# A change to a kernel

A Trainium2 kernel in raw Bass. Each change is traced through the code before it is run; then its result is given, and at the end why.

## The inputs

The reference program's inputs, by name, type and shape:

~~~text
L0_attn_x: float32 [8, 1024, 256]
L0_attn_phase: float32 [4, 256]
L0_attn_Wq: float32 [256, 1024]
L0_attn_bq: float32 [1024]
L0_attn_Wk: float32 [256, 1024]
L0_attn_bk: float32 [1024]
L0_attn_Wv: float32 [256, 1024]
L0_attn_bv: float32 [1024]
L0_attn_Wo: float32 [1024, 256]
L0_attn_bo: float32 [256]
L0_ffn_router_w: float32 [8, 256]
L0_ffn_router_b: float32 [8]
L0_ffn_temperature: float32 [1]
L0_ffn_wg: float32 [8, 256, 512]
L0_ffn_wp: float32 [8, 256, 512]
L0_ffn_wo: float32 [8, 512, 256]
~~~

## The kernel

This version passes the check below. Parts that the changes do not touch are left out, as marked.

~~~python
from contextlib import ExitStack
import concourse.bass as bass
from concourse import mybir
F32 = mybir.dt.float32
F32R = mybir.dt.float32r
I32 = mybir.dt.int32
ALU = mybir.AluOpType
ACT = mybir.ActivationFunctionType
AX = mybir.AxisListType
NB, S, D, H = 8, 1024, 256, 4
E, F = 8, 512
N = NB * S
NT = N // 128
NQ = NT // 4
NM = 2 * NT + E - 1
NW = NM + NM % 2
ITERS = 3
QE = 4
class Chain:
    def __init__(self, eng, sem):
        self.eng, self.sem, self.n = eng, sem, 0
    def __call__(self, ins):
        self.n += 1
        ins.then_inc(self.sem, 1)
        self.eng.wait_ge(self.sem, self.n)
def program(nc, x, phase, Wq, bq, Wk, bk, Wv, bv, Wo, bo, rw, rb, temp, wg, wp, wo, out):
    ctx = ExitStack()
    def sb(name, shape, dt=F32):
        return ctx.enter_context(nc.sbuf_tensor(name, shape, dt))
    def sem(name):
        return ctx.enter_context(nc.semaphore(name))
    with ctx:
        xf = x.rearrange("b s d -> (b s) d")
        of = out.rearrange("b s d -> (b s) d")
        xn_d = nc.dram_tensor("xn_d", [N, D], F32).ap()
        s_d = nc.dram_tensor("s_d", [N, D], F32).ap()
        u_d = nc.dram_tensor("u_d", [N, H * D], F32).ap()
        y_d = nc.dram_tensor("y_d", [2 * N + NM * 128, D], F32).ap()
        m_d = nc.dram_tensor("m_d", [128, 8192], F32).ap()
        brow_d = nc.dram_tensor("brow_d", [32, 128], F32).ap()
        WM = sb("WM", [128, 24576])
        X = WM[:, 0:NT * D].rearrange("p (n d) -> p n d", d=D)
        M_s = WM[:, 16384:24576].rearrange("p (k n) -> p k n", k=2)
        with nc.sbuf_tensor("OH", [128, 2048 + 16 * NW], F32R) as OH:
            pass
        AUX = sb("AUX", [128, 8192])
# ... lines 47 to 51 left out
        WH = sb("WH", [128, 2, 2048], F32R)
        WL = sb("WL", [128, 2, 2048], F32R)
        BR = sb("BR", [128, D])
        QT = WM[:, 0:16384].rearrange("p (x c n) -> p x c n", x=4, c=2)
        XB = sb("XB", [128, 4, D])
        XH = sb("XH", [128, 2, 512], F32R)
        XL = sb("XL", [128, 2, 512], F32R)
        XTJ = sb("XTJ", [128, 2, 4, 128])
        UN = sb("UN", [128, 3, 512])
        US = sb("US", [128, 3, 4, D])
        TM = sb("TM", [128, 512])
        AB = sb("AB", [128, 2, 512])
        AT = sb("AT", [128, 2, 128])
        AC = sb("AC", [128, 2, 128])
        AH = sb("AH", [128, 16])
        RO = AUX[:, 4496:5008].rearrange("p (a d) -> p a d", a=2)
        RO4 = AUX[:, 0:1024].rearrange("p (a d) -> p a d", d=D)
        XG = AUX[:, 0:512].rearrange("p (a d) -> p a d", a=2)
        XGT = AUX[:, 512:1024].rearrange("p (a k n) -> p a k n", a=2, k=2)
        GR = AUX[:, 1024:1536]
        HS = AUX[:, 1536:2560].rearrange("p (a f) -> p a f", a=2)
        HT = AB[:, :, :].rearrange("p a (c n) -> p a c n", c=4)
        YS = AUX[:, 2560:3072].rearrange("p (a d) -> p a d", a=2)
# ... lines 75 to 108 left out
        GP = sb("GP", [128, 4, 2, NQ])
        ioe_i = UN[:, 0, 128:136].bitcast(I32)
        ioe = sb("ioe", [128, E])
        rwT = big[0][:, 0:64].rearrange("p (k e) -> p k e", k=2)
        rwN, vecN = big[4][0:8, 0:256], big[3][0:32, 0:128]
        rb_b = sb("rb_b", [128, E])
# ... lines 115 to 117 left out
        SS = sb("SS", [128, 2, 16])
        SE = sb("SE", [128, 2, 16])
        SA = sb("SA", [128, 4, 16])
# ... lines 121 to 125 left out
        RT = AB
        RS = TM[:, :].rearrange("p (a n) -> p a n", a=2)
        ps = [ctx.enter_context(nc.psum_tensor(f"ps{i}", [128, 512], F32)) for i in range(8)]
        pXT, pS, pD = ps[3], ps[4:6], ps[7]
        def bank(g):
            q, c = divmod(g, 24)
            if c < 16:
                return ((0, 1, 2, 4, 5) if q <= QE else (0, 1, 2, 6, 7))[c % 5]
            return (c - 15) % 3
# ... lines 135 to 138 left out
        def pM(n):
            return ps[6][:, 256 * (n % 2):256 * (n % 2) + 256] if n < 4 * QE else ps[6 + n % 2][:, 0:256]
        bT, bH, bP, bG = ps[4:8]
        mb = ps[0], ps[1], ps[2], ps[4], ps[5]
        mG, mP, mX, mH, mY = ps[0:2], ps[2:4], ps[4], ps[5], ps[6:8]
        s_wv, s_wo, s_qk, s_vl, s_vt, s_sm = (sem(n) for n in ("s_wv", "s_wo", "s_qk", "s_vl", "s_vt", "s_sm"))
        s_x = [sem(f"s_x{i}") for i in range(NQ)]
# ... lines 146 to 152 left out
        s_var, s_sd, s_xn, s_xv = sem("s_var"), sem("s_sd"), sem("s_xn"), sem("s_xv")
        s_ln, s_rm, s_re, s_r = sem("s_ln"), sem("s_rm"), sem("s_re"), sem("s_r")
        s_rt, s_rtc, s_sc, s_rw0, s_rwl = (sem(n) for n in ("s_rt", "s_rtc", "s_sc", "s_rw0", "s_rwl"))
        s_sv, s_sa, s_sp = sem("s_sv"), sem("s_sa"), sem("s_sp")
# ... lines 157 to 188 left out
        def ro(n):
            return RO[:, n % 2, :] if n < 4 * QE else RO4[:, n % 4, :]
        def cs(q):
            if q < NQ - 1:
                return cY1, cY2, cN, cX
            return [M_s[:, i // 2, 2048 * (i % 2):2048 * (i % 2) + 1024].rearrange("p (i d) -> p i d", d=D)
                    for i in range(4)]
        def blk(ap, q):
            return ap[512 * q:512 * q + 512, :].rearrange("(i p) d -> p i d", p=128)
        def rows(ap, q):
            v = ap[S * (q // 2):S * (q // 2) + S, :].rearrange("(h z i r) d -> z h r i d", h=H, z=2, i=4)
            return v[q % 2]
        def halves(q):
            h = 2 * (q % 2)
            v = xn_d[S * (q // 2):S * (q // 2) + S, :].rearrange("(z p h) d -> p h z d", z=2, h=H)
            return v[:, h:h + 2, :, :]
# ... lines 205 to 207 left out
        def _(e):
# ... lines 209 to 226 left out
            def load_xb(q):
                e.wait_ge(s_x[q], 48)
                e.wait_ge(s_xt, 2 * q)
                for a in range(2):
                    e.dma_start(XB[:, 2 * a:2 * a + 2, :], halves(q)[:, a, :, :]).then_inc(s_xb, 16)
# ... lines 232 to 235 left out
            def write_u(q, c):
                w = 8 * q + c
                j = c // 2
                e.wait_ge(s_ca, 24 * q + 16 + c + 1)
                e.dma_start(u_out[q, j, :, 512 * (c % 2):512 * (c % 2) + 512], UN[:, w % 3, :]).then_inc(s_uw[w % 3], 16)
            def load_u(n):
                w = 8 * (n // 4) + 8
                for i in range(3):
                    e.wait_ge(s_uw[i], 16 * ((w - i + 2) // 3))
                if n >= 3:
                    e.wait_ge(s_mx, n - 2)
                e.dma_start(US[:, n % 3, :, :], u_in[n]).then_inc(s_us[n % 3], 16)
            def store_r(n):
                if n < 4 * QE:
                    e.wait_ge(s_pm, n + 1)
                    e.dma_start(s_d[128 * n:128 * n + 128, :], ro(n)).then_inc(s_rs[n % 2], 16)
            def store_c(q):
                e.wait_ge(s_ro, 4 * (q - QE) + 4)
                for h in range(H):
                    e.dma_start(rows(of, q)[h], cs(q)[3][h:128:4]).then_inc(s_o, 16)
            def load_c(q):
                y1, y2, xn, xx = cs(q)
                e.dma_start(y1, blk(y_d, q)).then_inc(s_cl, 16)
                e.dma_start(y2, blk(y_d[N:2 * N, :], q)).then_inc(s_cl, 16)
                e.dma_start(xn, blk(xn_d, q)).then_inc(s_cl, 16)
                if QE < q < NQ - 1:
                    e.wait_ge(s_o, 64 * (q - QE))
                for h in range(H):
                    e.dma_start(xx[h:128:4], rows(xf, q)[h]).then_inc(s_cl, 16)
            def load_e(k):
                if k:
                    e.wait_ge(s_es, 64 * k)
                e.dma_start(cE1, blk(y_d, k)).then_inc(s_e1, 16)
                e.dma_start(cE2, blk(y_d[N:2 * N, :], k)).then_inc(s_e1, 16)
                e.dma_start(cE3, blk(xn_d, k)).then_inc(s_e1, 16)
            def reload_e(k):
                e.wait_ge(s_eg, k + 1)
                e.dma_start(cE1, blk(s_d, k)).then_inc(s_e2, 16)
                for h in range(H):
                    e.dma_start(cE3[h:128:4], rows(xf, k)[h]).then_inc(s_e2, 16)
            def store_e(k):
                e.wait_ge(s_eo, k + 1)
                for h in range(H):
                    e.dma_start(rows(of, k)[h], cE3[h:128:4]).then_inc(s_es, 16)
            def results(q, q1):
                for n in range(4 * q - 4, 4 * q):
                    if n % 4 == 0:
                        load_u(n + 3)
                    store_r(n)
                    if q == QE == q1 and n % 4 == 1:
                        e.wait_ge(s_s, 4 * QE)
                        for x in range(E):
# ... lines 288 to 292 left out
            def segment(q0, q1):
                for q in range(q0, q1):
# ... lines 295 to 298 left out
                    for c in range(8):
                        write_u(q, c)
                        if q > q0:
                            if c == 3:
                                load_u(4 * q - 1)
                            elif c in (5, 7):
                                store_r(4 * q - 4 + (c - 5) // 2)
                    for i in range(3):
                        if i == 1 and q > q0:
                            store_r(4 * q - 2)
                        load_u(4 * q + i)
# ... lines 310 to 345 left out
        def _(e):
# ... lines 347 to 379 left out
            def marks(n):
                for k in range(2):
                    j = 2 * n + k
                    if j % 4 == 3:
                        continue
                    if j >= 16:
                        e.wait_ge(s_od, j - 15)
                    e.tensor_scalar(rank1h[:, j % 16, :], ior_f, slot_p[:, k, n:n + 1], mark[:, k, n:n + 1],
                                    ALU.is_equal, ALU.mult).then_inc(s_oa, 1)
# ... lines 389 to 391 left out
            for n in range(NT):
                marks(n)
                if n == 20:
                    xtj(2)
                    ch(e.iota(dum_i, [[1, NM]], base=2 * N + 256, channel_multiplier=NM))
                    e.tensor_copy(dum, dum_i).then_inc(s_dum, 1)
                elif n == 54:
                    xtj(3)
            e.wait_ge(s_gi, 1)
            for q in range(NQ):
                e.wait_ge(s_x[q], 48)
            for m in range(NM + 5):
                if m < NM:
                    if m >= 2:
                        e.wait_ge(s_gt, m - 1)
                    e.indirect_dma_start(XG[:, m % 2, :], None, xn_d,
                                         bass.IndirectOffsetOnAxis(gidx[:, m:m + 1], 0)).then_inc(s_g[m % 2], 16)
                if m >= 5:
                    e.wait_ge(s_ye, m - 4)
                    e.indirect_dma_start(y_d, bass.IndirectOffsetOnAxis(toks[:, m - 5:m - 4], 0),
                                         YS[:, (m - 5) % 2, :], None).then_inc(s_y[(m - 5) % 2], 16)
            def total(q):
                if q < QE:
                    e.wait_ge(s_e1, 48 * q + 48)
                    y1, y2, xn = cE1, cE2, cE3
                else:
                    e.wait_ge(s_cl, 112 * (q - QE + 1))
                    y1, y2, xn, _ = cs(q)
                for i in range(4):
                    for k, y in enumerate((y1, y2)):
                        ins = e.tensor_tensor(y[:, i, :], y[:, i, :], GP[:, i, k, q, None].broadcast_to([128, D]),
                                              ALU.mult)
                ch(ins)
                for i in range(4):
                    ins = e.tensor_tensor(y1[:, i, :], y1[:, i, :], y2[:, i, :], ALU.add)
                ch(ins)
                for i in range(4):
                    ins = e.tensor_tensor(y1[:, i, :], y1[:, i, :], xn[:, i, :], ALU.add)
                ins.then_inc(s_et if q < QE else s_ct, 1)
            def result(n):
                r, i = ro(n), n % 4
                _, y2, _, xx = cs(n // 4)
                e.wait_ge(s_pm, n + 1)
                e.wait_ge(s_cg, n // 4 - QE + 1)
                ch(e.tensor_tensor(r, r, y2[:, i, :], ALU.mult))
                e.tensor_tensor(xx[:, i, :], r, xx[:, i, :], ALU.add).then_inc(s_ro, 1)
            def finish(q):
                for n in range(4 * q, 4 * q + 4):
                    result(n)
            e.wait_ge(s_gp, 2)
            for q in range(QE, NQ + 1):
                if q < NQ:
                    xtj(q)
                if q > QE:
                    total(q - 1)
                if q in host:
                    total(host[q])
                if q > QE:
                    finish(q - 1)
        @block.scalar
        def _(e):
            ch = Chain(e, s_ac)
            e.dma_start(rwN, rw).then_inc(s_vl, 16)
            e.dma_start(vecN[0:8, :], phase.rearrange("h (c p) -> (h c) p", p=128)).then_inc(s_vl, 16)
            for i, v in enumerate((bq, bk, bv)):
                e.dma_start(vecN[8 * i + 8:8 * i + 16, :], v.rearrange("(c p) -> c p", p=128)).then_inc(s_vl, 16)
            e.dma_start(rb_b[:, :], rb.partition_broadcast(128)).then_inc(s_sm, 16)
            e.dma_start(tmp_b[:, 0:1], temp.partition_broadcast(128)).then_inc(s_sm, 16)
            e.dma_start(bo_b[:, :], bo.partition_broadcast(128)).then_inc(s_sm, 16)
            def deviation(g):
                e.wait_ge(s_var, g + 1)
                v = tA[:, 8 * g:8 * g + 8]
                e.activation(v, v, ACT.Sqrt, bias=eps[:, 0:1]).then_inc(s_sd, 1)
            def routed(i):
                e.wait_ge(s_rt, i + 1)
                if i >= 2:
                    e.wait_ge(s_rm, i - 1)
                e.activation(RT[:, i % 2, 0:512], (bT, bH)[i % 2][:, :], ACT.Copy).then_inc(s_rtc, 1)
            e.wait_ge(s_const, 3)
            deviation(0)
            for i in range(NT // 2):
                g = i // 4
                if i % 4 == 0:
                    e.wait_ge(s_ln, g + 1)
                elif i % 4 == 2 and g < 7:
                    deviation(g + 1)
                for n in (2 * i, 2 * i + 1)[:2 - i % 2]:
                    e.activation(X[:, n, :], X[:, n, :], ACT.Identity, bias=nmr[:, n:n + 1],
                                 scale=rstd[:, n:n + 1]).then_inc(s_xn, 1)
                if i:
                    routed(i - 1)
            routed(NT // 2 - 1)
            e.wait_ge(s_sinv, 1)
            e.activation(trig[:, 1, :], php[:, 1, :], ACT.Sin)
            e.activation(trig[:, 0, :], php[:, 2, :], ACT.Sin).then_inc(s_sina, 1)
            def xt(q, k):
                e.wait_ge(s_xt, 2 * q + k + 1)
                if q:
                    e.wait_ge(s_ch, 24 * q - 8)
                    e.wait_ge(s_xtj, 2 * q)
                e.activation(XH[:, k, :], pXT[:, :], ACT.Copy).then_inc(s_xtc, 1)
            xt(0, 0)
            for k in range(4):
                e.wait_ge(s_wvt, k + 1)
                e.activation(WvT[:, 2 * k:2 * k + 2, :].rearrange("p c n -> p (c n)"), ps[k % 3][:, :],
                             ACT.Copy).then_inc(s_wvtc, 1)
            sc, t, ex = big[0], big[1], big[2]
            side = {}
            def sink(it, k):
                o, i, f = ((ex, t, ACT.Exp), (sm[2], sm[1], ACT.Ln),
                           (ex, t, ACT.Exp), (sm[2], bP[:, 128:192], ACT.Ln))[k]
                if k == 3:
                    e.wait_ge(s_sp, 3 * it + 3)
                else:
                    e.wait_ge(s_sv, 6 * it + (1, 2, 5)[k])
                e.activation(o, i, f).then_inc(s_sa, 1)
            def sink_end():
                e.wait_ge(s_sv, 6 * ITERS + 1)
                e.activation(ex, sc, ACT.Exp).then_inc(s_sa, 1)
            fold = {0: (0, 1), 3: (0, 2), 6: (0, 3), 8: (1, 0), 10: (1, 1), 14: (1, 2), 16: (1, 3)}
            for c, a in {1: (2, 0), 3: (2, 1), 12: (2, 2), 17: (2, 3)}.items():
                side[c] = lambda a=a: sink(*a)
            side[18] = sink_end
            sink(0, 0)
            xt(0, 1)
            for j in range(18):
                e.wait_ge(s_m, j + 1)
                if j < 16:
                    k, g, jp = j // 8, j // 2 % 4, j % 2
                    if j == 8:
                        e.wait_ge(s_wsp, 4)
                    e.activation(M_s[:, k, :].rearrange("p (j g o) -> p j g o", j=4, g=4)[:, 2 * jp:2 * jp + 2, g, :],
                                 mb[j % 5][:, :].rearrange("p (j o) -> p j o", j=2), ACT.Copy).then_inc(s_mc, 1)
                else:
                    jp = j - 16
                    e.activation(c4[:, 512 * jp:512 * jp + 512], mb[j % 5][0:4, :], ACT.Copy).then_inc(s_mc, 1)
                if j in fold:
                    sink(*fold[j])
            def silu(q):
                if q < QE:
                    e.wait_ge(s_et, q + 1)
                    e.activation(cE2, cE1, ACT.Silu).then_inc(s_eg, 1)
                else:
                    e.wait_ge(s_ct, q - QE + 1)
                    y1, y2, _, _ = cs(q)
                    e.activation(y2, y1, ACT.Silu).then_inc(s_cg, 1)
            def segment(q0, q1):
                if q0 == 0:
                    for q in range(NQ):
                        e.wait_ge(s_x[q], 48)
                for q in range(q0, q1):
                    for c in range(24):
                        e.wait_ge(s_ch, 24 * q + c + 1)
                        b = ps[bank(24 * q + c)][:, :]
                        if c < 16:
                            x, i = c // 8, c % 8
                            e.activation(QT[:, 2 * x, i % 2, :].rearrange("p (t h) -> p t h", h=H)[:, :, i // 2], b,
                                         ACT.Identity, bias=bcs[:, x, 0, i:i + 1],
                                         scale=trig[:, 0, i:i + 1]).then_inc(s_ca, 1)
                        else:
                            w = 8 * q + c - 16
                            if w >= 3:
                                e.wait_ge(s_uw[w % 3], 16 * (w // 3))
                            e.activation(UN[:, w % 3, :], b, ACT.Copy).then_inc(s_ca, 1)
                        if 24 * q + c in side:
                            side[24 * q + c]()
                        if q > QE and c == 18:
                            silu(q - 1)
                        if q + 1 < q1 and c in (17, 20):
                            xt(q + 1, c // 20)
                    for i in range(4):
                        n = 4 * q + i
                        e.wait_ge(s_sub, n + 1)
                        e.activation(SE[:, n % 2, :], SS[:, n % 2, :], ACT.Exp, scale=1.0 / 16).then_inc(s_exp, 1)
                        if i == 1 and q in host:
                            silu(host[q])
                if q1 == NQ:
                    silu(NQ - 1)
            e.wait_ge(s_trig, 1)
            segment(0, QE)
            def gt(m):
                e.wait_ge(s_gt, m + 1)
                if m >= 2:
                    e.wait_ge(s_u, m - 1)
                e.activation(XGT[:, m % 2, :, :].rearrange("p k n -> p (k n)"), mX[:, 0:256],
                             ACT.Copy).then_inc(s_gtc, 1)
            def relu(m):
                e.wait_ge(s_u, m + 1)
                if m >= 1:
                    e.wait_ge(s_h, m)
                e.activation(GR[:, :], mG[m % 2][:, :], ACT.Relu).then_inc(s_gr, 1)
            def ht(m):
                e.wait_ge(s_ht, m + 1)
                if m >= 2:
                    e.wait_ge(s_dn, m - 1)
                e.activation(HT[:, m % 2, :, :].rearrange("p c n -> p (c n)"), mH[:, :], ACT.Copy).then_inc(s_htc, 1)
            def ye(m):
                e.wait_ge(s_dn, m + 1)
                if m >= 2:
                    e.wait_ge(s_y[m % 2], 16 * (m // 2))
                e.activation(YS[:, m % 2, :], mY[m % 2][:, 0:256], ACT.Copy).then_inc(s_ye, 1)
            gt(0)
            for m in range(NM + 2):
                if m < NM:
                    relu(m)
                if m + 1 < NM:
                    gt(m + 1)
                if 1 <= m <= NM:
                    ht(m - 1)
                if m >= NM:
                    xt(QE, m - NM)
                if m >= 2:
                    ye(m - 2)
            segment(QE, NQ)
        @block.tensor
        def _(e):
            e.wait_ge(s_const, 1)
            e.wait_ge(s_vl, 80)
            e.transpose(bP[:, 0:32], vecN, ident[0:32, 0:32])
            for k in range(2):
                mm = e.transpose(bP[:, 32 + 8 * k:40 + 8 * k], rwN[:, 128 * k:128 * k + 128], ident[0:8, 0:8])
            mm.then_inc(s_vt, 1)
            def turned():
                e.wait_ge(s_wv, 16)
                for i in range(4):
                    if i >= 3:
                        e.wait_ge(s_wvtc, i - 2)
                    for c in range(2):
                        for k in range(2):
                            col = 128 * (2 * i + c)
                            mm = e.transpose(ps[i % 3][:, 256 * c + 128 * k:256 * c + 128 * k + 128],
                                             Wv_s[:, k, col:col + 128], ident[:, :])
                    mm.then_inc(s_wvt, 1)
            def rt(i):
                if i >= 2:
                    e.wait_ge(s_rtc, i - 1)
                e.wait_ge(s_xn, 2 * i + 2 - (i + 1) // 2)
                if i % 2:
                    e.wait_ge(s_xv, (i + 1) // 2)
                for n in range(2):
                    for k in range(2):
                        mm = e.transpose((bT, bH)[i % 2][:, 256 * k + 128 * n:256 * k + 128 * n + 128],
                                         X[:, 2 * i + n, 128 * k:128 * k + 128], ident[:, :])
                mm.then_inc(s_rt, 1)
            def rmm(i):
                e.wait_ge(s_rtc, i + 1)
                g, a = i // 4, 32 * (i % 4)
                if a == 0 and g >= 3:
                    e.wait_ge(s_re, g - 2)
                for k in range(2):
                    mm = e.matmul(ps[g % 3][a:a + 32, 0:256], rwT[:, k, :], RT[:, i % 2, 256 * k:256 * k + 256],
                                  start=(k == 0), stop=(k == 1))
                mm.then_inc(s_rm, 1)
            def back(g):
                e.wait_ge(s_re, g + 1)
                if g >= 2:
                    e.wait_ge(s_sc, g - 1)
                for n in range(2):
                    mm = e.transpose((bP, bG)[g % 2][:, 128 * n:128 * n + 128], RS[:, g % 2, 128 * n:128 * n + 128], ident[:, :])
                mm.then_inc(s_r, 1)
            for i in range(NT // 2 + 1):
                if i < NT // 2:
                    rt(i)
                if i == 1:
                    e.wait_ge(s_rwl, 2)
                if i >= 1:
                    rmm(i - 1)
                if i >= 6 and i % 4 == 2:
                    back(i // 4 - 1)
            back(7)
            e.wait_ge(s_const, 3)
            side = {}
            def sink(it, k):
                e.wait_ge(s_sv, 6 * it + (3, 4, 6)[k])
                if k == 0:
                    mm = e.transpose(bP[0:64, 0:128], sm[3], ident[:, :])
                elif k == 1:
                    mm = e.matmul(bP[:, 256:320], ones[0:64, :], sm[5][0:64, :], start=True, stop=True)
                else:
                    mm = e.matmul(bP[:, 128:192], ones[:, :], sm[6], start=True, stop=True)
                mm.then_inc(s_sp, 1)
            def sink_end():
                e.wait_ge(s_sv, 6 * ITERS + 2)
                e.matmul(bG[:, :], upper, big[5], start=True, stop=True)
                e.matmul(bP[:, :], ones[:, :], big[5], start=True, stop=True).then_inc(s_sp, 1)
            fold = {3: (0, 0), 4: (0, 1), 7: (0, 2), 13: (1, 0), 14: (1, 1), 17: (1, 2)}
            for c, a in {9: (2, 0), 12: (2, 1), 17: (2, 2)}.items():
                side[c] = lambda a=a: sink(*a)
            side[24 + 1] = sink_end
            def xt(q, k):
                n = 2 * q + k
                if q and k == 0:
                    e.wait_ge(s_xb, 32 * q)
                if n:
                    e.wait_ge(s_xtd, n)
                src = XB if q else X
                for i in range(4):
                    mm = e.transpose(pXT[:, 128 * i:128 * i + 128], src[:, i, 128 * k:128 * k + 128], ident[:, :])
                mm.then_inc(s_xt, 1)
            xt(0, 0)
            turned()
            xt(0, 1)
            e.wait_ge(s_wvtc, 4)
            e.wait_ge(s_wo, 32)
            for j in range(18):
                if j >= 5:
                    e.wait_ge(s_mc, j - 4)
                jp = j % 2
                wo_r = Wo_s[jp].rearrange("p (j c) o -> p c j o", c=2)
                for c in range(2):
                    if j < 16:
                        k, g = j // 8, j // 2 % 4
                        mm = e.matmul(mb[j % 5][:, :], WvT[:, 2 * g + c, 128 * k:128 * k + 128], wo_r[:, c, :, :],
                                      start=(c == 0), stop=(c == 1))
                    else:
                        mm = e.matmul(mb[j % 5][0:4, :], bvT[:, c:8:2], wo_r[:, c, :, :],
                                      start=(c == 0), stop=(c == 1))
                mm.then_inc(s_m, 1)
                if j in fold:
                    sink(*fold[j])
            def ring(n):
                o = prior[n]
                if o is not None:
                    e.wait_ge(s_ca, o + 1)
                    e.wait_ge(s_cd, 16 * (o // 24) + min(o % 24 + 1, 16))
                if bank(n) >= 6:
                    e.wait_ge(s_pm, 4 * (n // 24) - 4)
                elif bank(n) >= 4 and n >= 24:
                    e.wait_ge(s_sm1, 4 * (n // 24))
                return ps[bank(n)]
            def scores(n):
                if n >= 2:
                    e.wait_ge(s_sm1, n - 1)
                for c in range(4):
                    col = 128 * (4 * (n % 4) + c)
                    for x in range(2):
                        for h in range(2):
                            mm = e.matmul(pS[n % 2][:, 128 * c:128 * c + 128], QT[:, x, h, col:col + 128],
                                          QT[:, 2 + x, h, col:col + 128], start=(x == h == 0), stop=(x == h == 1))
                mm.then_inc(s_s, 1)
            def mix(n):
                e.wait_ge(s_atc, n + 1)
                e.wait_ge(s_ub, n + 1)
                if n == 0:
                    e.wait_ge(s_disp, 1)
                else:
                    e.wait_ge(s_pm, n if n <= 4 * QE else n - 1)
                for c in range(4):
                    mm = e.matmul(pM(n)[32 * c:32 * c + 32, :],
                                  AT[:, n % 2, 32 * c:32 * c + 32], US[:, n % 3, c, :], start=True, stop=True)
                mm.then_inc(s_mx, 1)
            def place(js):
                for j in js:
                    e.wait_ge(s_oa, 3 * (j // 4) + min(j % 4, 2) + 1)
                    e.wait_ge(s_ob, 2 * (j // 4) + (2 if j % 4 == 3 else 1))
                    e.matmul(pD[:, 0:NW], rank1h[:, j % 16, :], tile1h[:, j % 16, :],
                             start=(j == 0), stop=(j == 2 * NT - 1)).then_inc(s_od, 1)
            def weigh():
                e.wait_ge(s_sel, 1)
                gv = gate.rearrange("p k (b h z) -> p k b h z", b=NB, h=H)
                for i in range(4):
                    for h in range(H):
                        mm = e.matmul(pD[:, 32 * i:32 * i + 32], seli[:, h, i, :], gv[:, :, :, h, :],
                                      start=(h == 0), stop=(h == 3))
                mm.then_inc(s_gp, 1)
            def segment(q0, q1):
                for q in range(q0, q1):
                    e.wait_ge(s_xtc, 2 * q + 2)
                    e.wait_ge(s_xtd, 2 * q + 2)
                    for c in range(24):
                        b = ring(24 * q + c)
                        if c < 16:
                            for k in range(2):
                                for w, xx in ((WH, XH), (WH, XL), (WL, XH)):
                                    mm = e.matmul(b[:, :], w[:, k, 128 * c:128 * c + 128], xx[:, k, :],
                                                  start=(k == 0 and w is WH and xx is XH), stop=(k == 1 and w is WL))
                        else:
                            if c == 16:
# ... lines 770 to 772 left out
                            a = c - 16
                            if q == QE and a % 2 == 0:
                                e.wait_ge(s_ml[a // 2], 16)
                            for k in range(2):
# ... lines 777 to 781 left out
                        place(lists.get((q, c), ()))
                        if q > q0 and c in (18, 20, 22, 23):
                            if c == 18:
                                e.wait_ge(s_ca, 24 * q + 16)
                                e.wait_ge(s_cd, 16 * q + 16)
                            mix(4 * q - 4 + (18, 20, 22, 23).index(c))
                        if q + 1 < q1 and c in (17, 20):
                            xt(q + 1, c // 20)
                    e.wait_ge(s_ca, 24 * q + 16)
# ... lines 791 to 802 left out
            def gt(m):
                e.wait_ge(s_g[m % 2], 16 * (m // 2 + 1))
                if m >= 1:
                    e.wait_ge(s_gtc, m)
                for k in range(2):
                    mm = e.transpose(mX[:, 128 * k:128 * k + 128], XG[:, m % 2, 128 * k:128 * k + 128], ident[:, :])
                mm.then_inc(s_gt, 1)
            regs = [e.alloc_register(f"eo{i}") for i in range(4)]
            def up(m):
                e.reg_load(regs[m % 4], eoff[0:1, m:m + 1])
                off[m] = e.snap(regs[m % 4], min_val=0, max_val=7 * 1024)
                e.wait_ge(s_gtc, m + 1)
                if m >= 2:
                    e.wait_ge(s_h, m - 1)
                for b, base in ((mG[m % 2], 0), (mP[m % 2], 16384)):
                    for k in range(2):
                        mm = e.matmul(b[:, :], XGT[:, m % 2, k, :], WM[:, bass.ds(off[m] + (base + 512 * k), 512)],
                                      start=(k == 0), stop=(k == 1))
                mm.then_inc(s_u, 1)
            def ht(m):
                e.wait_ge(s_h, m + 1)
                if m >= 1:
                    e.wait_ge(s_htc, m)
                for c in range(4):
                    mm = e.transpose(mH[:, 128 * c:128 * c + 128], HS[:, m % 2, 128 * c:128 * c + 128], ident[:, :])
                mm.then_inc(s_ht, 1)
            def down(m):
                if m == 0:
                    e.wait_ge(s_wol, 16 * E)
                e.wait_ge(s_htc, m + 1)
                if m >= 2:
                    e.wait_ge(s_ye, m - 1)
                for c in range(4):
                    mm = e.matmul(mY[m % 2][:, 0:256], HT[:, m % 2, c, :],
                                  WM[:, bass.ds(off[m] + (8192 + 256 * c), 256)], start=(c == 0), stop=(c == 3))
                mm.then_inc(s_dn, 1)
            e.wait_ge(s_wgl, 32 * E)
            e.wait_ge(s_eoff, 1)
            e.wait_ge(s_gi, 1)
            e.wait_ge(s_pm, 4 * QE)
            e.wait_ge(s_ca, 24 * QE)
            gt(0)
            for m in range(NM + 2):
                if m < NM:
                    up(m)
                if m + 1 < NM:
                    gt(m + 1)
                if 1 <= m <= NM:
                    ht(m - 1)
                if m >= NM:
                    xt(QE, m - NM)
                if m >= 2:
                    down(m - 2)
            e.wait_ge(s_h, NM)
            segment(QE, NQ)
        @block.vector
        def _(e):
            ch = Chain(e, s_vc)
            TWO_PI_HI, TWO_PI_LO = 6.28125, 0.0019353071795864769
            MAGIC = 12582912.0
            PI = 3.1415925
            t0, r, t2 = php[:, 0, :], php[:, 1, :], php[:, 2, :]
            def angles():
                ch(e.tensor_scalar(t0, pht, 0.15915494309189535, None, ALU.mult))
                ch(e.tensor_scalar(t0, t0, MAGIC, None, ALU.add))
                ch(e.tensor_scalar(t0, t0, -MAGIC, None, ALU.add))
                ch(e.scalar_tensor_tensor(r, t0, -TWO_PI_HI, pht, ALU.mult, ALU.add))
                ch(e.scalar_tensor_tensor(r, t0, -TWO_PI_LO, r, ALU.mult, ALU.add))
                ch(e.tensor_scalar(r, r, -PI, PI, ALU.max, ALU.min))
                ch(e.scalar_tensor_tensor(t2, r, -1.0, r, ALU.mult, ALU.max))
                e.tensor_scalar(t2, t2, -1.0, 1.5707963267948966, ALU.mult, ALU.add).then_inc(s_sinv, 1)
            def rotations():
                e.wait_ge(s_sina, 1)
                for a in range(2):
                    for b in range(2):
                        ins = e.tensor_tensor(bcs[:, a, b, :], bqk[:, a, :], trig[:, b, :], ALU.mult)
                ins.then_inc(s_trig, 1)
            e.wait_ge(s_const, 1)
            e.tensor_reduce(maskt[:, :], ident[:, :].rearrange("p (t h) -> p t h", h=H), AX.X, ALU.add)
            ch(e.tensor_reduce(maskr[:, :], ident[:, :].rearrange("p (r a) -> p r a", a=16), AX.X, ALU.add))
            ch(e.tensor_reduce(mask8[:, :], maskt[:, :].rearrange("p (a t) -> p t a", t=8), AX.X, ALU.add))
            def stats(q):
                e.wait_ge(s_x[q], 16)
                for i in range(4):
                    ins = e.bn_stats(st[:, 4 * q + i, :], X[:, 4 * q + i, :])
                return ins
            def moments(g):
                o = slice(8 * g, 8 * g + 8)
                e.tensor_tensor(mean[:, o], st[:, o, 1], st[:, o, 4], ALU.add)
                ch(e.tensor_tensor(rstd[:, o], st[:, o, 1], st[:, o, 4], ALU.subtract))
                e.tensor_tensor(tA[:, o], st[:, o, 2], st[:, o, 5], ALU.add)
                e.tensor_scalar(mean[:, o], mean[:, o], 0.5, None, ALU.mult)
                ch(e.scalar_tensor_tensor(rstd[:, o], rstd[:, o], 0.25, rstd[:, o], ALU.mult, ALU.mult))
                e.scalar_tensor_tensor(tA[:, o], tA[:, o], 1.0 / D, rstd[:, o], ALU.mult, ALU.add).then_inc(s_var, 1)
            def scales(g):
                o = slice(8 * g, 8 * g + 8)
                e.wait_ge(s_sd, g + 1)
                ch(e.reciprocal(rstd[:, o], tA[:, o]))
                e.scalar_tensor_tensor(nmr[:, o], mean[:, o], -1.0, rstd[:, o], ALU.mult, ALU.mult).then_inc(s_ln, 1)
            def routed(g):
                e.wait_ge(s_rm, 4 * g + 4)
                if g >= 2:
                    e.wait_ge(s_r, g - 1)
                e.tensor_copy(RS[:, g % 2, :], ps[g % 3][:, 0:256]).then_inc(s_re, 1)
            def scored(g):
                e.wait_ge(s_r, g + 1)
                e.tensor_tensor(SC[:, 64 * g:64 * g + 64].rearrange("p (a n e) -> p n a e", a=4, n=2),
                                (bP, bG)[g % 2][:, 0:256].rearrange("p (n a e) -> p n a e", n=2, a=4)[:, :, :, 0:E],
                                rb_b[:, None, None, :].broadcast_to([128, 2, 4, E]), ALU.add).then_inc(s_sc, 1)
            def split(i):
                w, k = i // 2, i % 2
                cols = slice(1024 * w, 1024 * w + 1024)
                e.wait_ge(s_qk, 64)
                ch(e.tensor_copy(WH[:, k, cols], Wst[w][k]))
                e.tensor_tensor(WL[:, k, cols], Wst[w][k], WH[:, k, cols].bitcast(F32), ALU.subtract).then_inc(s_wsp, 1)
            sc, t, ex, oh1, oh2, sel, tT, cum, one, pos = big[0:10]
            SC = big[1]
            m64, s64, l64, cm, cmx, dg, cs = sm[0:7]
            def ne(a):
                return a.rearrange("p (n e) -> p n e", e=E)
            def bie(a):
                return a.rearrange("p (b i e) -> p b i e", b=NB, i=8)
            def over_e(a):
                return a[:, :, None].broadcast_to([128, NT, E])
            def over_n(a):
                return a[:, None, :].broadcast_to([128, NT, E])
            def over_i(a):
                return a.rearrange("p (b e) -> p b e", e=E)[:, :, None, :].broadcast_to([128, NB, 8, E])
            side = {}
            e.wait_ge(s_io, 1)
            ch(e.tensor_copy(iom[:, :], iom_i[:, 0:NM]))
            ch(e.tensor_copy(ioe[:, :], ioe_i))
            ch(e.tensor_copy(iom_f, iom_i[:, :]))
            ch(e.tensor_copy(ior_f, ior_i[:, :]))
            ch(e.memset(one, 1.0))
            ch(e.tensor_scalar(mark.bitcast(I32), mark.bitcast(I32), 16, None, ALU.logical_shift_left))
            e.wait_ge(s_vt, 1)
            e.wait_ge(s_rw0, 1)
            e.tensor_copy(vec[:, :, :].rearrange("p a c -> p (a c)"), bP[:, 0:32]).then_inc(s_rwl, 1)
            e.tensor_copy(rwT[:, :, 0:E], bP[:, 32:48].rearrange("p (k e) -> p k e", k=2)).then_inc(s_rwl, 1)
            for g in range(8):
                stats(2 * g)
                if g >= 3:
                    scored(g - 3)
                if g >= 2:
                    routed(g - 2)
                ch(stats(2 * g + 1))
                moments(g)
                scales(g)
                for n in (8 * g + 3, 8 * g + 7):
                    e.wait_ge(s_ln, g + 1)
                    e.tensor_scalar(X[:, n, :], X[:, n, :], rstd[:, n:n + 1], nmr[:, n:n + 1],
                                    ALU.mult, ALU.add).then_inc(s_xv, 1)
                if g == 2:
                    e.wait_ge(s_sm, 16 * 3)
                    ch(e.tensor_scalar(tmp_b[:, 0:1], tmp_b[:, 0:1], 0.1, None, ALU.max))
                    ch(e.reciprocal(tmp_b[:, 1:2], tmp_b[:, 0:1]))
            angles()
            scored(5)
            routed(6)
            scored(6)
            routed(7)
            scored(7)
            e.wait_ge(s_sc, 8)
            ch(e.tensor_scalar(sc, SC, tmp_b[:, 1:2], None, ALU.mult))
            def sink(it, k):
                if k == 0:
                    ch(e.tensor_reduce(m64, ne(sc), AX.X, ALU.max))
                    e.tensor_tensor(ne(t), ne(sc), over_e(m64), ALU.subtract).then_inc(s_sv, 1)
                elif k == 1:
                    e.wait_ge(s_sa, 4 * it + 1)
                    e.tensor_reduce(s64, ne(ex), AX.X, ALU.add).then_inc(s_sv, 1)
                elif k == 2:
                    e.wait_ge(s_sa, 4 * it + 2)
                    ch(e.tensor_tensor(ne(sc), ne(t), over_e(l64), ALU.subtract))
                    e.tensor_reduce(cm, sc.rearrange("p (b i e) -> p b e i", b=NB, i=8), AX.X,
                                    ALU.max).then_inc(s_sv, 1)
                elif k == 3:
                    e.wait_ge(s_sp, 3 * it + 1)
                    ch(e.tensor_reduce(cmx[0:64, 0:1], bP[0:64, 0:128], AX.X, ALU.max))
                    e.tensor_scalar(dg[0:64, :], ident[0:64, 0:64], cmx[0:64, 0:1], None, ALU.mult).then_inc(s_sv, 1)
                elif k == 4:
                    e.wait_ge(s_sp, 3 * it + 2)
                    e.tensor_tensor(bie(t), bie(sc), over_i(bP[:, 256:320]), ALU.subtract).then_inc(s_sv, 1)
                elif k == 5:
                    e.wait_ge(s_sa, 4 * it + 3)
                    e.tensor_reduce(cs, ex.rearrange("p (b i e) -> p b e i", b=NB, i=8), AX.X,
                                    ALU.add).then_inc(s_sv, 1)
                else:
                    e.wait_ge(s_sa, 4 * it + 4)
                    ins = e.tensor_tensor(bie(sc), bie(t), over_i(l64), ALU.subtract)
                    if it + 1 < ITERS:
                        ch(ins)
                        sink(it + 1, 0)
                    else:
                        ins.then_inc(s_sv, 1)
            for c, a in {2: (2, 1), 4: (2, 2), 8: (2, 3), 11: (2, 4), 13: (2, 5), 17: (2, 6)}.items():
                side[c] = lambda a=a: sink(*a)
            v1, v2, f1, den, rec = sm[7:12]
            def top(g, v, f, oh):
                ch(e.tensor_reduce(v, ne(g), AX.X, ALU.max))
                ch(e.tensor_tensor(ne(t), ne(g), over_e(v), ALU.is_equal))
                ch(e.tensor_tensor(ne(t), ne(t), over_n(ioe[:, :]), ALU.mult))
                ch(e.tensor_reduce(f, ne(t), AX.X, ALU.max))
                ch(e.tensor_tensor(ne(oh), over_n(ioe[:, :]), over_e(f), ALU.is_equal))
            def gates():
                e.wait_ge(s_sa, 4 * ITERS + 1)
                ch(e.tensor_reduce(s64, ne(ex), AX.X, ALU.add))
                ch(e.tensor_scalar(s64, s64, 1e-8, None, ALU.add))
                ch(e.reciprocal(m64, s64))
                ch(e.tensor_tensor(ne(ex), ne(ex), over_e(m64), ALU.mult))
            def top1():
                top(ex, v1, f1, oh1)
                ch(e.scalar_tensor_tensor(sc, oh1, -4.0, ex, ALU.mult, ALU.add))
            def top2():
                top(sc, v2, f1, oh2)
                e.tensor_tensor(sel, oh1, oh2, ALU.add).then_inc(s_sv, 1)
                ch(e.tensor_tensor(den, v1, v2, ALU.add))
                ch(e.tensor_scalar(den, den, 1e-8, None, ALU.add))
                ch(e.reciprocal(rec, den))
                e.tensor_tensor(gate[:, 0, :], v1, rec, ALU.mult)
                e.tensor_tensor(gate[:, 1, :], v2, rec, ALU.mult)
            def ranks():
                e.wait_ge(s_sp, 3 * ITERS + 1)
                ch(e.tensor_copy(tT.rearrange("p (e n) -> p e n", e=E), bP[:, :].rearrange("p (n e) -> p e n", e=E)))
                ch(e.tensor_tensor_scan(cum, one, tT, 0.0, ALU.mult, ALU.add))
                ch(e.tensor_tensor(t, cum, tT, ALU.subtract))
                c8 = cum.rearrange("p (e n) -> p e n", e=E)[:, :, NT - 1]
                e8 = t.rearrange("p (e n) -> p e n", e=E)[:, :, 0]
                cnt, ntf, tend, tst, off = (sm[12][:, 8 * i:8 * i + 8] for i in range(5))
                ch(e.tensor_tensor(cnt, c8, e8, ALU.subtract))
                ch(e.tensor_scalar(i8[:, 0, :], cnt, 127.0, None, ALU.add))
                ch(e.tensor_scalar(i8[:, 1, :], i8[:, 0, :], 7, None, ALU.arith_shift_right))
                ch(e.tensor_copy(ntf, i8[:, 1, :]))
                ch(e.tensor_tensor_scan(tend, one[:, 0:8], ntf, 0.0, ALU.mult, ALU.add))
                ch(e.tensor_tensor(tst, tend, ntf, ALU.subtract))
                ch(e.scalar_tensor_tensor(off, tst, 128.0, e8, ALU.mult, ALU.subtract))
                ch(e.tensor_tensor(ne(pos), ne(bG[:, :]), t.rearrange("p (e n) -> p n e", e=E), ALU.add))
                ch(e.tensor_tensor(ne(pos), ne(pos), over_n(off), ALU.add))
            def slotted(k, oh):
                p = sm[13].bitcast(I32)
# ... lines 1044 to 1055 left out
            def experts():
                tend = sm[12][:, 16:24]
                em3 = em.rearrange("p (m e) -> p m e", e=7)
                ch(e.tensor_tensor(em3, iom[:, :, None].broadcast_to([128, NM, 7]),
                                   tend[:, None, 0:7].broadcast_to([128, NM, 7]), ALU.is_ge))
                ch(e.tensor_reduce(iom[:, :], em3, AX.X, ALU.add))
                e.tensor_scalar(eoff[:, 0:NM], iom[:, :], 1024.0, None, ALU.mult).then_inc(s_eoff, 1)
# ... lines 1063 to 1069 left out
            def xt(q, k):
                e.wait_ge(s_xtc, 2 * q + k + 1)
                e.tensor_tensor(XL[:, k, :], pXT[:, :], XH[:, k, :].bitcast(F32), ALU.subtract).then_inc(s_xtd, 1)
# ... lines 1073 to 1087 left out
            def g4(a, n):
                return a[:, n % 2, :].rearrange("p (c g) -> p c g", g=H)
            diag = maskt[:, None, :, None].broadcast_to([128, 4, 32, H])
            def soft_a(n):
                e.wait_ge(s_s, n + 1)
                e.tensor_tensor(TM[:, :].rearrange("p (c t g) -> p c t g", c=4, g=H),
                                pS[n % 2][:, :].rearrange("p (c t g) -> p c t g", c=4, g=H), diag,
                                ALU.mult).then_inc(s_sm1, 1)
                e.wait_ge(s_sm1, n + 1)
                ch(e.tensor_reduce(g4(SS, n), TM[:, :].rearrange("p (c t g) -> p c g t", c=4, g=H), AX.X, ALU.add))
                ch(e.tensor_reduce(sx[:, 0, :], g4(SS, n), AX.X, ALU.max))
                e.tensor_tensor(g4(SS, n), g4(SS, n), sx[:, 0, :, None].broadcast_to([128, 4, 4]),
                                ALU.subtract).then_inc(s_sub, 1)
            def soft_b(n):
                e.wait_ge(s_exp, n + 1)
                ch(e.tensor_reduce(sx[:, 1, :], g4(SE, n), AX.X, ALU.add))
                ch(e.reciprocal(sx[:, 2, :], sx[:, 1, :]))
                e.tensor_tensor(SA[:, n % 4, :].rearrange("p (c g) -> p c g", g=H), g4(SE, n),
                                sx[:, 2, :, None].broadcast_to([128, 4, 4]), ALU.mult).then_inc(s_sa2, 1)
# ... lines 1107 to 1122 left out
            def biased(n):
                if n == 0:
                    e.wait_ge(s_b3, 16 * 8)
                e.wait_ge(s_us[n % 3], 16 * (n // 3 + 1))
                u = US[:, n % 3, :, :]
                e.tensor_tensor(u, u, BR[:, None, :].broadcast_to([128, 4, D]), ALU.add).then_inc(s_ub, 1)
            def mixed(n):
                e.wait_ge(s_mx, n + 1)
                if 2 <= n < 4 * QE:
                    e.wait_ge(s_rs[n % 2], 16 * (n // 2))
                if n >= 4 * QE + 4:
                    e.wait_ge(s_ro, n - 4 * QE - 3)
                e.tensor_tensor(ro(n), pM(n), bo_b[:, :], ALU.add).then_inc(s_pm, 1)
            def early(k):
                e.wait_ge(s_e2, 80 * k + 80)
                ch(e.tensor_tensor(cE1, cE1, cE2, ALU.mult))
                e.tensor_tensor(cE3, cE1, cE3, ALU.add).then_inc(s_eo, 1)
            def marks(gs):
                e.wait_ge(s_disp, 1)
                for g in gs:
                        if g >= 4:
                            e.wait_ge(s_od, 4 * g - 12)
                        e.tensor_tensor(tile1h[:, 4 * (g % 4):4 * (g % 4) + 4, :].rearrange("p (n k) m -> p n k m", k=2),
                                        iom_f[:, None, None, :].broadcast_to([128, 2, 2, NW]),
                                        slot_m[:, :, 2 * g:2 * g + 2].rearrange("p k n -> p n k")[:, :, :, None]
                                        .broadcast_to([128, 2, 2, NW]), ALU.is_equal).then_inc(s_ob, 1)
                        e.tensor_scalar(rank1h[:, (4 * g + 3) % 16, :], ior_f, slot_p[:, 1, 2 * g + 1:2 * g + 2],
                                        mark[:, 1, 2 * g + 1:2 * g + 2], ALU.is_equal, ALU.mult).then_inc(s_ob, 1)
# ... lines 1151 to 1171 left out
            def segment(q0, q1):
# ... lines 1173 to 1178 left out
                for q in range(q0, q1):
                    for c in range(24):
                        if c < 16:
                            e.wait_ge(s_ca, 24 * q + c + 1)
                            x, i = c // 8, c % 8
                            e.tensor_scalar(QT[:, 2 * x + 1, i % 2, :].rearrange("p (t h) -> p t h", h=H)[:, :, i // 2],
                                            ps[bank(24 * q + c)][:, :], bqk[:, x, i:i + 1], trig[:, 1, i:i + 1],
                                            ALU.add, ALU.mult).then_inc(s_cd, 1)
                        if 24 * q + c in side:
# ... lines 1188 to 1195 left out
                        if (q, c) in firsts:
                            marks(firsts[q, c])
                        if q - 1 in host and c == 8:
                            early(host[q - 1])
                        if q + 1 < q1 and c in (17, 20):
                            xt(q + 1, c // 20)
                    if q == QE - 1:
# ... lines 1203 to 1230 left out
_INS = ['L0_attn_x', 'L0_attn_phase', 'L0_attn_Wq', 'L0_attn_bq', 'L0_attn_Wk', 'L0_attn_bk', 'L0_attn_Wv',
        'L0_attn_bv', 'L0_attn_Wo', 'L0_attn_bo', 'L0_ffn_router_w', 'L0_ffn_router_b', 'L0_ffn_temperature',
        'L0_ffn_wg', 'L0_ffn_wp', 'L0_ffn_wo']
def kernel(**inputs):
# ... lines 1235 to 1240 left out
    for name in _INS:
        a = _np.ascontiguousarray(inputs[name])
        arrays[f"in_{name}_dram"] = a
        args.append(nc.dram_tensor(f"in_{name}_dram", a.shape, _mybir.dt.from_np(a.dtype), kind="ExternalInput").ap())
    o = nc.dram_tensor("out_0_dram", (NB, S, D), _mybir.dt.float32, kind="ExternalOutput").ap()
# ... lines 1246 to 1249 left out
~~~

## The check

Each version is built for the chip and then run in the instruction-level simulator with its race detector on. The run must end, and the outputs must be finite and agree with the reference within bounds. A version can fail by a data race, a semaphore race, a deadlock, NaN or inf, wrong values, a read of memory that it has not written, or a refusal by the build. The simulator fills memory that was never written with NaN and refuses most reads of bytes that still belong to an earlier tile.

## Change 1, to the kernel above

~~~diff
--- before.py
+++ after.py
@@ -473,8 +473,10 @@
                 g = i // 4
                 if i % 4 == 0:
                     e.wait_ge(s_ln, g + 1)
-                elif i % 4 == 2 and g < 7:
-                    deviation(g + 1)
+                elif i == 1:
+                    deviation(1)
+                elif i % 4 == 2 and g < 6:
+                    deviation(g + 2)
                 for n in (2 * i, 2 * i + 1)[:2 - i % 2]:
                     e.activation(X[:, n, :], X[:, n, :], ACT.Identity, bias=nmr[:, n:n + 1],
                                  scale=rstd[:, n:n + 1]).then_inc(s_xn, 1)
@@ -636,10 +638,10 @@
             def rmm(i):
                 e.wait_ge(s_rtc, i + 1)
                 g, a = i // 4, 32 * (i % 4)
-                if a == 0 and g >= 3:
-                    e.wait_ge(s_re, g - 2)
+                if a == 0 and g >= 4:
+                    e.wait_ge(s_re, g - 3)
                 for k in range(2):
-                    mm = e.matmul(ps[g % 3][a:a + 32, 0:256], rwT[:, k, :], RT[:, i % 2, 256 * k:256 * k + 256],
+                    mm = e.matmul(ps[g % 4][a:a + 32, 0:256], rwT[:, k, :], RT[:, i % 2, 256 * k:256 * k + 256],
                                   start=(k == 0), stop=(k == 1))
                 mm.then_inc(s_rm, 1)
             def back(g):
@@ -656,8 +658,9 @@
                     e.wait_ge(s_rwl, 2)
                 if i >= 1:
                     rmm(i - 1)
-                if i >= 6 and i % 4 == 2:
-                    back(i // 4 - 1)
+                if i >= 10 and i % 4 == 2:
+                    back(i // 4 - 2)
+            back(6)
             back(7)
             e.wait_ge(s_const, 3)
             side = {}
@@ -903,7 +906,7 @@
                 e.wait_ge(s_rm, 4 * g + 4)
                 if g >= 2:
                     e.wait_ge(s_r, g - 1)
-                e.tensor_copy(RS[:, g % 2, :], ps[g % 3][:, 0:256]).then_inc(s_re, 1)
+                e.tensor_copy(RS[:, g % 2, :], ps[g % 4][:, 0:256]).then_inc(s_re, 1)
             def scored(g):
                 e.wait_ge(s_r, g + 1)
                 e.tensor_tensor(SC[:, 64 * g:64 * g + 64].rearrange("p (a n e) -> p n a e", a=4, n=2),
@@ -942,10 +945,6 @@
             e.tensor_copy(rwT[:, :, 0:E], bP[:, 32:48].rearrange("p (k e) -> p k e", k=2)).then_inc(s_rwl, 1)
             for g in range(8):
                 stats(2 * g)
-                if g >= 3:
-                    scored(g - 3)
-                if g >= 2:
-                    routed(g - 2)
                 ch(stats(2 * g + 1))
                 moments(g)
                 scales(g)
@@ -957,7 +956,13 @@
                     e.wait_ge(s_sm, 16 * 3)
                     ch(e.tensor_scalar(tmp_b[:, 0:1], tmp_b[:, 0:1], 0.1, None, ALU.max))
                     ch(e.reciprocal(tmp_b[:, 1:2], tmp_b[:, 0:1]))
+                if g >= 4:
+                    scored(g - 4)
+                if g >= 3:
+                    routed(g - 3)
             angles()
+            scored(4)
+            routed(5)
             scored(5)
             routed(6)
             scored(6)
~~~

### Trace

1. Hunks in order.
 - Scalar loop: `deviation(1)` moves to i == 1, and at i % 4 == 2 the call becomes `deviation(g + 2)` for g < 6. Touches `s_var`, `s_sd`, tA.
 - Tensor `rmm`: ring `ps[g % 3]` becomes `ps[g % 4]`, and the guard is `s_re >= g - 3` from g = 4. ps[3] is new here.
 - Tensor loop: `back(i // 4 - 2)` from i = 10, then `back(6)` and `back(7)` after the loop. Touches bP, bG, RS, `s_r`.
 - Vector `routed`: reads `ps[g % 4]`.
 - Vector loop: `scored(g-3)`/`routed(g-2)` leave the gap between the two `stats` calls. `scored(g-4)`/`routed(g-3)` come at the loop's end.
 - Vector tail: `scored(4)` and `routed(5)` are added after `angles()`.

2. Is every group still processed once and in order?
 - Deviations: 0 before the loop, 1 at i=1, 2 at i=2, 3 at i=6, 4 at i=10, 5 at 14, 6 at 18, 7 at i=22 (g=5). Eight calls in order, so `s_sd` g+1 means group g.
 - Backs: i=10,14,18,22,26,30 give 0..5, then 6 and 7.
 - `routed`: g=3..7 give 0..4, the tail gives 5,6,7.
 - `scored`: g=4..7 give 0..3, the tail gives 4,5,6,7.
 - `s_re`, `s_sc` and `s_r` each still reach 8, so the later `e.wait_ge(s_sc, 8)` is met.

3. Can the earlier deviations lock Scalar and Vector?
 - At i=1 Scalar waits `s_var` 2. Vector g=0 needs `s_sd` 1, given by `deviation(0)`, and its marks for n=3,7 wait only for `s_ln` 1. It then reaches `moments(1)`, which needs no later Scalar work.
 - At i=2 Scalar waits `s_var` 3. Vector's `scales(1)` has `s_sd` 2 from i=1, and g=1 has no `scored` or `routed`.
 - At i=6 it waits `s_var` 4. `scales(2)` has `s_sd` 3, and g=2 waits `s_sm` 48, from Scalar's own early DMAs.
 - These close on the printed lines. They also need x[2g+4] and x[2g+5] loaded ahead of later normalisation. The load issue lines (209 to 226) are left out, and the verdict does not rest on them.

4. Middle trips with Tensor included.
 - Scalar i=10 waits `s_var` 5. Vector must leave g=3, where `routed(0)` waits `s_rm` 4. `rmm(3)` runs in Tensor iteration 4 after `rt(4)`, which needs `s_xn` 2·4+2−2=8. Scalar's i=0..4 give 2+1+2+1+2=8. `rmm(3)` also needs `s_rtc` 4, from Scalar `routed(3)` at i=4. All precede i=10.
 - Scalar i=14 waits `s_var` 6, so Vector must leave g=4. `scored(0)` waits `s_r` 1, from `back(0)` in iteration 10. `rt(10)` needs `s_xn` 22−5=17, and Scalar has 6·2+5=17 at i=10. That trip's wait is on `moments(4)`, which comes before `scored(0)`. `rmm(9)` needs `s_rtc` 10, given at the end of Scalar i=10. `back(0)` needs `s_re` 1, from g=3. No cycle.
 - Scalar i=18 waits `s_var` 7. Vector g=5 needs `back(1)` at iteration 14 (`s_re` 2, from g=4), and `rt(14)` needs Scalar i=14, whose wait is on `moments(5)`, before `scored(1)`.
 - Scalar i=22 waits `s_var` 8. Vector g=6 needs `back(2)` at iteration 18: `s_re` 3 from g=5 and `s_sc` 1 from g=4.
 - Odd `rt(17)` needs `s_xv` 9, n=35, written in g=4 before its `scored`. `rt(21)` needs 11, n=43, in g=5. Both are available.

5. Last trips.
 - Vector g=7: `scales(7)` has `s_sd` 8 from Scalar i=22, and `scored(3)` needs `back(3)` at iteration 22, with `s_re` 4 from g=6 and `s_sc` 2 from g=5. `routed(4)` then needs `s_rm` 20, which is past.
 - Tail: `scored(4)` needs `back(4)` at 26 (`s_re` 5, `s_sc` 3). `routed(5)` needs `s_rm` 24 and `s_r` 4. `scored(5)` needs `back(5)` at 30 with `s_re` 6. `routed(6)` raises `s_re` to 7 before `scored(6)` waits for `back(6)`. `routed(7)` needs `s_rm` 32, from iteration 32, then `back(7)` has `s_re` 8 and `s_sc` 6.
 - `rmm(16)` needs `s_re` 1, `rmm(20)` 2, `rmm(24)` 3, `rmm(28)` 4, all given by Vector g=3..6. None lies after the back that Tensor still owes. The schedule runs through.

6. Does the four-bank ring overwrite an unread bank?
 - Group 4 reuses ps[0] after `s_re` 1, which is `routed(0)`'s completed read. Group 7 reuses ps[3] after `s_re` 4, `routed(3)`. In general g−3 counts reads 0..g−4.
 - The Trainium skill's PSUM page makes any two engines on one bank and quadrant at once a collision. The guard orders whole-bank reads before the first write (a == 0), and matmuls start and complete in program order, so the other three quadrants follow.
 - Vector reads all 128 partitions after `s_rm` 4g+4, so the four 32-row pieces are written, each with its own `start`.

7. Who else owns ps[3]?
 - `pXT` is ps[3]. Its first writer, `xt(0, 0)`, comes after `back(7)`, which waited `s_re` 8, so `routed(7)`'s read of ps[3] is finished. Scalar reads pXT only after `s_xt` 1.
 - The router's other banks are bT, bH, bP and bG = ps[4..7], disjoint from ps[0..3]. The opening transposes use bP.
 - `turned()` writes ps[0..2] and also follows `s_re` 8, which covers groups 4, 5 and 6.

8. RS and bP/bG keep two slots. Does the longer lag break them?
 - `routed(g)` waits `s_r` g−1, which is `back(g-2)` done with that RS slot. `back(g)` waits `s_sc` g−1, which is `scored(g-2)` done with that bank.
 - `back(0)` overwrites bP, whose first contents were copied out before `s_rwl` 2, waited at i=1.
 - All three pairs hold whatever the lag.

9. What did moving the Vector block remove?
 - The two `stats` calls are now adjacent, as they already were for g<2. They write different `st` rows, and the `ch` on the second precedes `moments`. Bn_stats and moments share no bytes with RS or SC.
 - `scored(0)` at g=4 reads `rb_b` after the `s_sm` 48 wait in g=2.
 - rwT lies in big[0]. `sc` overwrites it only after `routed(7)` saw `s_rm` 32 and `s_sc` reached 8.
 - In-place Sqrt on tA slice g touches eight columns per group, so an earlier deviation cannot meet another group's moments.

10. Weighing: no fault was found. The riskiest new access is group 7's use of ps[3] just before pXT. It closes at `e.wait_ge(s_re, g + 1)` in `back(7)`. The deadlock risk in the deeper lag closes by the counts of steps 3 to 5, with the unseen x loads the only residue. The forecast is a pass.

Verdict before the run: it passes the check (chance of passing: 90 in 100).

### Result

The version passed the check. It also gave the right result on a Trainium2 chip.

## Why change 1 passed

A near version deadlocked:

~~~text
DeadlockException: Deadlock detected!
simulate(): machine quiescent with 21 timeline(s) still parked — deadlock:
  core 0 I-1095: parked on SemWait { wait: SyncWait { sync_type: semaphore, id: 166, ant_name: Some("s_xtd"), wait_mode: sem_ge_imm, wait_value: Some(2), wait_reg: None }, receive_overhead_ns: 8 }
  core 0 I-21084: parked on SemWait { wait: SyncWait { sync_type: semaphore, id: 138, ant_name: Some("s_sd"), wait_mode: sem_ge_imm, wait_value: Some(4), wait_reg: None }, receive_overhead_ns: 7 }
[cut]
~~~

From that version to this one:

~~~diff
--- before.py
+++ after.py
@@ -474,6 +474,8 @@
                 if i % 4 == 0:
                     e.wait_ge(s_ln, g + 1)
-                elif i % 4 == 2 and g < 7:
-                    deviation(g + 1)
+                elif i == 1:
+                    deviation(1)
+                elif i % 4 == 2 and g < 6:
+                    deviation(g + 2)
                 for n in (2 * i, 2 * i + 1)[:2 - i % 2]:
                     e.activation(X[:, n, :], X[:, n, :], ACT.Identity, bias=nmr[:, n:n + 1],
@@ -657,6 +659,7 @@
                 if i >= 1:
                     rmm(i - 1)
-                if i >= 6 and i % 4 == 2:
-                    back(i // 4 - 1)
+                if i >= 10 and i % 4 == 2:
+                    back(i // 4 - 2)
+            back(6)
             back(7)
             e.wait_ge(s_const, 3)
~~~

The new order could most easily have broken in the loop Vector → Scalar → Tensor → Vector. `routed(g - 3)` now stands after `scales(g)`, so the first `s_re` increment needs `s_sd` at 4.

In the near version `deviation(3)` is issued at Scalar i = 10, while Tensor issues `back(0)` at i = 6 and waits for `s_re` 1. With Tensor held there, `rt(7)` is never issued. Scalar's `routed(7)`, at i = 8, then waits for `s_rt` 8 and never reaches i = 10. Vector stays in `scales(3)`, which fits the message's `s_sd` wait with value 4. The `s_xtd` wait is likely downstream, since its increments come after this phase.

Here `deviation(g + 2)` gives `s_sd` 4 at i = 6. `back(i // 4 - 2)` delays `back(0)` to i = 10, after `rt(7)` to `rt(10)`. Either edit alone appears to open this cycle; not run.

The later pairs also run: `back(1)` at i = 14 needs `s_re` 2 from Vector g = 4, and `scales(4)` has `s_sd` 5 from Scalar i = 10. Reuse of `ps[0]` is closed by `e.wait_ge(s_re, g - 3)`, and that of `ps[3]` by `pXT` by the `s_re` 8 wait in `back(7)`. The deciding rule, that each engine's stream waits in order, comes from the code and the message.

The trace in hindsight. The forecast was right. Steps 3 to 5 decided it: they walk the `s_sd`, `s_var`, `s_re`, `s_r` and `s_rtc` chains through the two moved calls, which is where the near version locked. They do not name Scalar's `s_rt` waits, one link of that cycle. The recount gives `s_xn` 8 and 17, `s_xv` 9 and 11, and backs 0 to 5 at i = 10 to 30, as written. Step 3 named the left-out x loads as an open doubt; the passing run settles that they do not lock the simulated schedule, and the chip run also gave the right result. The trace did not single out the old placements of `deviation` and `back` as the ones that would have locked.

To carry over. When a consumer is moved later in one engine's program, follow each cross-engine wait around the full loop with numbers. Check that the other engines' calls that feed it come early enough and those that need it come late enough.
